# A change to a kernel

A Trainium2 kernel in Tile for eight cores. Each change is traced through the code before it is run; then its result is given, and at the end why.

## The reference

~~~python
import numpy as np
import jax
import jax.numpy as jnp
def _softmax(x, axis=-1):
    return jax.nn.softmax(x, axis=axis)
def _gelu(x):
    return jax.nn.gelu(x, approximate=True)
def _silu(x):
    return jax.nn.silu(x)
def _sigmoid(x):
    return jax.nn.sigmoid(x)
def _layernorm(x, axis=-1, eps=1e-05):
    m = jnp.mean(x, axis=axis, keepdims=True)
    v = jnp.var(x, axis=axis, keepdims=True)
    return (x - m) / jnp.sqrt(v + eps)
def _scatter_add(tgt, idx, src, axis=0):
    return tgt.at[idx].add(src)
def _segment_sum(src, seg, n):
    return jax.ops.segment_sum(src, seg, n)
kernel_name = 'mk_adaln_d1_jaxref_r8_377d10'
def setup_float32(seed: int=0):
    np.random.seed(seed)
    _w = jnp.asarray
    def _L0_attn_setup():
        import jax, jax.numpy as jnp
        import numpy as np
        B, T, C = (4, 512, 128)
        key = jax.random.key(0)
        x = jax.random.normal(key, (B, T, C), dtype=jnp.float32)
        return {'x': x}
    _L0_attn_in = _L0_attn_setup()
    def _L0_ffn_setup():
        import jax, jax.numpy as jnp
        import numpy as np
        B, SEQ, D, E, F = (4, 128, 128, 8, 512)
        CAPACITY = 2
        key = jax.random.key(0)
        ks = jax.random.split(key, 8)
        x = jax.random.normal(ks[0], (B, SEQ, D), jnp.float32)
        gate_weight = jax.random.normal(ks[1], (E, D), jnp.float32) * 0.006
        W1 = jax.random.normal(ks[2], (E, D, F), jnp.float32) * (1.0 / np.sqrt(D))
        b1 = jnp.zeros((E, F), jnp.float32)
        W2 = jax.random.normal(ks[3], (E, F, D), jnp.float32) * (1.0 / np.sqrt(F))
        b2 = jnp.zeros((E, D), jnp.float32)
        Ws1 = jax.random.normal(ks[4], (D, F), jnp.float32) * (1.0 / np.sqrt(D))
        bs1 = jnp.zeros((F,), jnp.float32)
        Ws2 = jax.random.normal(ks[5], (F, D), jnp.float32) * (1.0 / np.sqrt(F))
        bs2 = jnp.zeros((D,), jnp.float32)
        return {'x': x, 'gate_weight': gate_weight, 'W1': W1, 'b1': b1, 'W2': W2, 'b2': b2, 'Ws1': Ws1, 'bs1': bs1, 'Ws2': Ws2, 'bs2': bs2}
    _L0_ffn_in = _L0_ffn_setup()
    _L0_c = _w((lambda *s: np.random.randn(*s).astype(np.float32) * 0.05)(2, 128))
    _L0_wmod = _w((lambda *s: np.random.randn(*s).astype(np.float32) * 0.05)(128, 6 * 128) * 128 ** (-0.5))
    _d = {'L0_attn_x': _L0_attn_in['x'], 'L0_ffn_gate_weight': _L0_ffn_in['gate_weight'], 'L0_ffn_W1': _L0_ffn_in['W1'], 'L0_ffn_b1': _L0_ffn_in['b1'], 'L0_ffn_W2': _L0_ffn_in['W2'], 'L0_ffn_b2': _L0_ffn_in['b2'], 'L0_ffn_Ws1': _L0_ffn_in['Ws1'], 'L0_ffn_bs1': _L0_ffn_in['bs1'], 'L0_ffn_Ws2': _L0_ffn_in['Ws2'], 'L0_ffn_bs2': _L0_ffn_in['bs2'], 'L0_c': _L0_c, 'L0_wmod': _L0_wmod}
    _x0 = _d['L0_attn_x']
    _d['L0_attn_x'] = jax.random.normal(jax.random.fold_in(jax.random.key(0), 1), (2, 2048, 128), dtype=_x0.dtype)
    del _x0
    return _d
def reference_float32(L0_attn_x, L0_ffn_gate_weight, L0_ffn_W1, L0_ffn_b1, L0_ffn_W2, L0_ffn_b2, L0_ffn_Ws1, L0_ffn_bs1, L0_ffn_Ws2, L0_ffn_bs2, L0_c, L0_wmod):
    def _L0_attn_ref(x):
        import jax, jax.numpy as jnp
        import numpy as np
        B, T, C = (4, 512, 128)
        t = x.shape[1]
        tril = jnp.tril(jnp.ones((t, t), dtype=x.dtype))
        wei = jnp.where(tril == 0, -jnp.inf, jnp.zeros((t, t), dtype=x.dtype))
        wei = jax.nn.softmax(wei, axis=-1)
        out = jnp.einsum('ts,bsc->btc', wei, x)
        return out
    def _L0_ffn_ref(x, gate_weight, W1, b1, W2, b2, Ws1, bs1, Ws2, bs2):
        import jax, jax.numpy as jnp
        import numpy as np
        B, SEQ, D, E, F = (4, 128, 128, 8, 512)
        CAPACITY = 2
        Bb, s, Dd = x.shape
        Ee = gate_weight.shape[0]
        xf = x.reshape(-1, Dd)
        S = xf.shape[0]
        logits = xf @ gate_weight.T
        scores = jax.nn.softmax(logits, axis=-1).T
        k = S * CAPACITY
        vals, idx = jax.lax.top_k(scores.reshape(-1), k)
        eidx = idx // S
        tidx = idx % S
        gate = jnp.zeros((Ee, S), x.dtype).at[eidx, tidx].add(vals)
        h = jax.nn.gelu(jnp.einsum('sd,edf->esf', xf, W1) + b1[:, None, :], approximate=True)
        y = jnp.einsum('esf,efd->esd', h, W2) + b2[:, None, :]
        out = jnp.einsum('es,esd->sd', gate, y)
        shared = jax.nn.gelu(xf @ Ws1 + bs1, approximate=True) @ Ws2 + bs2
        out = out + shared
        return out.reshape(Bb, s, Dd)
    x = L0_attn_x
    mod = (_silu(L0_c) @ L0_wmod).reshape(L0_c.shape[0], 6, 1, -1)
    sa, ca, ga, sb, cb, gb = (mod[:, 0], mod[:, 1], mod[:, 2], mod[:, 3], mod[:, 4], mod[:, 5])
    ga = (2 * (ga >= 0) - 1) * jnp.maximum(jnp.abs(ga), 0.25)
    gb = (2 * (gb >= 0) - 1) * jnp.maximum(jnp.abs(gb), 0.25)
    h = _layernorm(x, axis=-1) * (1 + ca) + sa
    x = x + ga * _L0_attn_ref(h)
    h = _layernorm(x, axis=-1) * (1 + cb) + sb
    x = x + gb * _L0_ffn_ref(h, L0_ffn_gate_weight, L0_ffn_W1, L0_ffn_b1, L0_ffn_W2, L0_ffn_b2, L0_ffn_Ws1, L0_ffn_bs1, L0_ffn_Ws2, L0_ffn_bs2)
    return x
_drawn_inputs = setup_float32
def setup_float32(seed=0):
    import zlib
    import numpy as np
    out = dict(_drawn_inputs(seed))
    spreads = {'L0_ffn_b1': (0.0, 2.0),
     'L0_ffn_b2': (0.0, 0.8),
     'L0_ffn_bs1': (0.0, 0.515),
     'L0_ffn_bs2': (0.0, 0.34)}
    factors = {}
    for name, (base, spread) in spreads.items():
        noise = np.random.default_rng([zlib.crc32(name.encode()), seed]).standard_normal(out[name].shape)
        drawn = base * np.exp(spread * noise) if base else spread * noise
        out[name] = jnp.asarray(drawn.astype(out[name].dtype))
    for name, factor in factors.items():
        out[name] = (out[name] * factor).astype(out[name].dtype)
    return out
def setup_inputs():
    return {k: jnp.asarray(v).astype(jnp.bfloat16) for k, v in setup_float32(0).items()}
def reference(**inputs):
    out = reference_float32(**{k: v.astype(jnp.float32) for k, v in inputs.items()})
    return jax.tree.map(lambda v: v.astype(jnp.bfloat16), out)
~~~

## The kernel

This version passes the check below.

~~~python
import numpy as np
import ml_dtypes
from concourse import mybir
import concourse.bass as bass
AF = mybir.ActivationFunctionType
ALU = mybir.AluOpType
AX = mybir.AxisListType
F32 = mybir.dt.float32
BF = mybir.dt.bfloat16
I16 = mybir.dt.int16
T = 512
KTOP = 8192.0
D = 128
E = 8
ALPHA = 0.25
RG = [list(range(8))]
def input_shard_spec():
    return {
        "L0_attn_x": ("core_a", ("core_b", "hbm"), None),
        "L0_c": ("core_a", None),
    }
def _tables():
    bf = ml_dtypes.bfloat16
    p = np.arange(128)
    caus = np.zeros((8, 128, 8, 128), np.float32)
    pref = np.zeros((8, 33, 4, 128), np.float32)
    pref[:, 32] = 1.0
    for r in range(8):
        for j in range(4):
            inv = 1.0 / (512 * (r % 4) + 4 * p + j + 1.0)
            caus[r, :, j, :] = (p[:, None] <= p[None, :]) * inv[None, :]
            caus[r, :, 4 + j, :] = (p[:, None] < p[None, :]) * inv[None, :]
            for s in range(8):
                if s // 4 == r // 4 and s < r:
                    pref[r, s, j, :] = inv
    f32c = np.zeros((128, 196), np.float32)
    f32c[:, :128] = np.eye(128) - 1.0 / 128
    f32c[:, 128:160] = np.repeat(np.eye(32), 4, axis=0)
    f32c[:, 160:192] = np.repeat(np.arange(32)[:, None] > np.arange(32)[None, :], 4, axis=0)
    f32c[:, 192:196] = np.arange(128)[:, None] % 4 == np.arange(4)[None, :]
    cst = np.zeros((128, 520), np.uint16)
    cst[:, :392] = f32c.view(np.uint16)
    cst[:, 392:] = np.eye(128).astype(bf).view(np.uint16)
    return (caus.reshape(8, 128, 1024).astype(bf), pref.reshape(8, 33, 512).astype(bf), cst.view(bf))
def kernel(tc, ins, outs):
    nc = tc.nc
    ET = mybir.EngineType
    caus_np, pref_np, cst_np = _tables()
    caus_d = nc.inline_tensor(caus_np, "tab_caus")
    pref_d = nc.inline_tensor(pref_np, "tab_pref")
    cst_d = nc.inline_tensor(cst_np, "tab_cst")
    with tc.sbuf_pool(name="sb", bufs=1) as sb, tc.sbuf_pool(name="wk", bufs=4) as wk, \
            tc.psum_pool(name="psb", bufs=2) as psb, tc.psum_pool(name="psy", bufs=2) as psy, \
            tc.psum_pool(name="psa", bufs=1) as psa, tc.psum_pool(name="psm", bufs=1) as psm:
        slots = sb.tile([8, 128], BF, name="slots")
        hall = [sb.tile([128, 8, 32], F32, name=f"hall{k}") for k in range(2)]
        every = [sb.tile([128, 8, n * D], BF, name=f"every{k}") for k, n in enumerate((2, 2))]
        with tc.collective(replica_groups=RG, shared_outs=[t[:] for t in (slots, *hall, *every)], sems=6) as cc:
            with tc.manual_schedule(engines={ET.PE, ET.DVE, ET.Activation, ET.SP, ET.Pool}):
                _body(tc, cc, ins, outs, (caus_d, pref_d, cst_d), sb, wk, psb, psy, psa, psm, slots, hall, every)
class _Plan:
    LAT = {"PE": 0.2, "ACT": 0.15, "DVE": 0.13, "Pool": 0.15, "SP": 0.1}
    AHEAD = {"PE": 0.2, "ACT": 0.1, "DVE": 0.3, "Pool": 1.2, "SP": 0.0}
    def __init__(self):
        self.ops = {}
    def add(self, name, eng, dur, prio, fn, deps=(), t0=0.0, tail=0.0):
        assert name not in self.ops
        self.ops[name] = dict(eng=eng, dur=dur, prio=prio, fn=fn, deps=list(deps), t0=t0, tail=tail)
    def run(self):
        left, end, free, order = dict(self.ops), {}, {e: 0.0 for e in self.LAT}, []
        while left:
            best = None
            for eng in self.LAT:
                cand = []
                for n, o in left.items():
                    if o["eng"] == eng and all(d in end for d in o["deps"]):
                        r = o["t0"]
                        for d in o["deps"]:
                            p = self.ops[d]
                            same = p["eng"] == eng and eng in ("PE", "ACT", "Pool") and not p["tail"]
                            r = max(r, end[d] + p["tail"] + (0.0 if same else self.LAT[p["eng"]]))
                        cand.append((max(r, free[eng]), n, o))
                if not cand:
                    continue
                first = min(c[0] for c in cand)
                s, n, o = min((c for c in cand if c[0] <= first + (self.AHEAD[eng] if c[2]["prio"] < 0 else 0.0)),
                              key=lambda c: (c[2]["prio"], c[0]))
                if best is None or s < best[0]:
                    best = (s, n, o)
            s, n, o = best
            end[n] = s + o["dur"]
            free[o["eng"]] = end[n]
            order.append((s, len(order), n))
            del left[n]
        for s, _, n in sorted(order):
            self.ops[n]["fn"]()
        return order
def _after(tc, later, earlier):
    tc.add_manual_dep(later.ins, earlier.ins.name,
                      mybir.DependencyInfo(mybir.DependencyClass.Sync, mybir.DependencyReason.DATA),
                      reason="keep the DMA queues free for the exchange")
def _body(tc, cc, ins, outs, tabs, sb, wk, psb, psy, psa, psm, slots, hall, every):
    nc = tc.nc
    V, S, P, G = nc.vector, nc.scalar, nc.tensor, nc.gpsimd
    x, c, wmod = ins["L0_attn_x"], ins["L0_c"], ins["L0_wmod"]
    caus_d, pref_d, cst_d = tabs
    sem_x, sem_h0, sem_h1, *sem_o = cc.sems
    xt = sb.tile([128, 4, D], BF, name="xt")
    nc.sync.dma_start(out=xt[:], in_=x[0].rearrange("(p j) d -> p j d", j=4))
    cT = sb.tile([128, 1], BF, name="cT")
    nc.scalar.dma_start(out=cT[:], in_=c[:, :].rearrange("o d -> d o"))
    wm = sb.tile([128, 768], BF, name="wm")
    nc.sync.dma_start(out=wm[:], in_=wmod[:, :])
    b1 = sb.tile([128, 4, 512], BF, name="b1")
    G.memset(b1[:].rearrange("p e f -> p (e f)").bitcast(F32), 0.0)
    eps = sb.tile([128, 1], F32, name="eps")
    V.memset(eps[:], 1e-5)
    pre = sb.tile([128, 1], F32, name="pre")
    S.activation(out=pre[:], in_=eps[:], func=AF.Gelu_apprx_tanh)
    ones = sb.tile([128, 512], BF, name="ones")
    V.memset(ones[:], 1.0)
    tiny = sb.tile([128, 1], F32, name="tiny")
    V.memset(tiny[:], 1e-30)
    sg8 = sb.tile([33, 128], BF, name="sg8")
    V.memset(sg8[:], 0.0)
    gw = sb.tile([8, D], BF, name="gw")
    cst = sb.tile([128, 520], BF, name="cst")
    nc.sync.dma_start(out=cst[:], in_=cst_d[:, :])
    nc.sync.dma_start(out=gw[:], in_=ins["L0_ffn_gate_weight"][:, :])
    f32c = cst[:, 0:392].bitcast(F32)
    ident = cst[:, 392:520]
    w1 = [sb.tile([128, n, 512], BF, name=f"w1_{i}") for i, n in enumerate((1, 4, 2, 2))]
    w2 = [sb.tile([128, n, 4, D], BF, name=f"w2_{i}") for i, n in enumerate((1, 4, 4))]
    w1x = lambda e: w1[0][:, 0] if e == 0 else (w1[1][:, e - 1] if e < 5 else w1[2 + (e - 5) // 2][:, (e - 5) % 2])
    w2x = lambda e: w2[0][:, 0] if e == 0 else w2[1 + (e - 1) // 4][:, (e - 1) % 4]
    nc.sync.dma_start(out=w1[2][:], in_=ins["L0_ffn_W1"][4:6].rearrange("e d f -> d e f"))
    pid = nc.sync.partition_id()
    caus = sb.tile([128, 1024], BF, name="caus")
    nc.sync.dma_start(out=caus[:], in_=caus_d[bass.ds(pid, 1), :, :].rearrange("o p f -> (o p) f"))
    pref = sb.tile([33, 512], BF, name="pref")
    nc.sync.dma_start(out=pref[:], in_=pref_d[bass.ds(pid, 1), :, :].rearrange("o p f -> (o p) f"))
    nc.sync.dma_start(out=w1[3][:], in_=ins["L0_ffn_W1"][6:8].rearrange("e d f -> d e f"))
    G.dma_start(out=b1[0:1], in_=ins["L0_ffn_b1"][4:8, :].unsqueeze(0))
    b1t = sb.tile([128, 5, 4], BF, name="b1t")
    nc.scalar.dma_start(out=b1t[:, 0], in_=ins["L0_ffn_bs1"][:].rearrange("(p c) -> p c", c=4))
    nc.scalar.dma_start(out=b1t[:, 1:5], in_=ins["L0_ffn_b1"][0:4, :].rearrange("e (p c) -> p e c", c=4))
    b1c = sb.tile([128, 5, 4], F32, name="b1c")
    iot = sb.tile([128, 32, 4], I16, name="iot")
    G.iota(iot[:], pattern=[[1, 32], [0, 4]], base=0, channel_multiplier=0)
    b2 = sb.tile([33, D], BF, name="b2")
    G.memset(b2[:], 0.0)
    gT = sb.tile([33, 4, 128], BF, name="gT")
    G.memset(gT[:].rearrange("p j t -> p (j t)").bitcast(F32), 0.0)
    G.memset(gT[32:33], 1.0)
    ones32 = sb.tile([128, 128], BF, name="ones32")
    V.memset(ones32[:], 1.0 / (128 * ALPHA))
    onesf = sb.tile([32, 128], F32, name="onesf")
    V.memset(onesf[:], 1.0)
    acc = psa.tile([128, 4, D], F32, name="acc")
    for _ in range(5):
        P.matmul(acc[:], ones[:, 0:128], ones[:], start=True, stop=True)
    st1 = sb.tile([128, 4, 6], F32, name="st1")
    mv1 = sb.tile([128, 4, 2], F32, name="mv1")
    rs1 = sb.tile([128, 2, 4], F32, name="rs1")
    th = sb.tile([128, 1], F32, name="th")
    hc = sb.tile([128, 1], F32, name="hc")
    sil = sb.tile([128, 1], F32, name="sil")
    parts = sb.tile([128, 3], BF, name="parts")
    S.activation(out=th[:], in_=cT[:], func=AF.Tanh, scale=0.5)
    V.bn_stats(out=st1[:, 0], in_=xt[:, 0])
    V.tensor_scalar(out=hc[:], in0=cT[:], scalar1=0.5, scalar2=None, op0=ALU.mult)
    V.scalar_tensor_tensor(out=sil[:], in0=th[:], scalar=1.0, in1=hc[:], op0=ALU.add, op1=ALU.mult)
    V.bn_stats(out=st1[:, 1], in_=xt[:, 1])
    V.tensor_copy(out=parts[:, 0:1], in_=sil[:])
    V.bn_stats(out=st1[:, 2], in_=xt[:, 2])
    V.tensor_tensor(out=parts[:, 1:2], in0=sil[:], in1=parts[:, 0:1], op=ALU.subtract)
    rem = sb.tile([128, 1], F32, name="rem")
    V.tensor_tensor(out=rem[:], in0=sil[:], in1=parts[:, 0:1], op=ALU.subtract)
    V.bn_stats(out=st1[:, 3], in_=xt[:, 3])
    V.tensor_tensor(out=parts[:, 2:3], in0=rem[:], in1=parts[:, 1:2], op=ALU.subtract)
    for j in range(4):
        V.bn_aggr(out=mv1[:, j], in_=st1[:, j])
    S.activation(out=rs1[:, 0], in_=mv1[:, :, 1], func=AF.Sqrt, bias=eps[:], scale=1.0)
    modp = psy.tile([128, 512], F32, name="modp", tag="y")
    for k in range(2):
        P.matmul(modp[:, 0:384], parts[:, k:k + 1].broadcast_to([128, 128]), wm[:, 0:384], start=k == 0, stop=False,
                 skip_group_check=True)
    P.matmul(modp[:, 256:384], parts[:, 2:3].broadcast_to([128, 128]), wm[:, 256:384], start=False, stop=True,
             skip_group_check=True)
    colp = psm.tile([128, 512], F32, name="colp", tag="m")
    for i, base in enumerate((384, 512)):
        for k in range(3):
            P.matmul(colp[:, i:i + 1], wm[:, base:base + 128], parts[:, k:k + 1], start=k == 0, stop=k == 2)
    for k in range(3):
        P.matmul(colp[:, 256:384], parts[:, k:k + 1].broadcast_to([128, 128]), wm[:, 640:768], start=k == 0, stop=k == 2)
    gtp = psy.tile([128, 8], BF, name="gtp", tag="y")
    P.transpose(gtp[:], gw[:], ident[0:8, 0:8])
    gtc = sb.tile([128, 8], BF, name="gtc")
    S.activation(out=gtc[:], in_=gtp[:], func=AF.Copy)
    def gain(bank, name, dt):
        g2 = bank[:, 256:384]
        ab = sb.tile([128, 128], F32, name=name + "a")
        S.activation(out=ab[:], in_=g2, func=AF.Abs)
        sg = sb.tile([128, 128], F32, name=name + "s")
        S.activation(out=sg[:], in_=g2, func=AF.Sign, bias=tiny[:])
        g = sb.tile([128, 128], dt, name=name)
        return g, lambda: V.scalar_tensor_tensor(out=g[:], in0=ab[:], scalar=0.25, in1=sg[:], op0=ALU.max, op1=ALU.mult)
    gab, fa = gain(modp, "ga", F32)
    cols = sb.tile([128, 3], F32, name="cols")
    V.reciprocal(out=rs1[:, 1], in_=rs1[:, 0])
    xn = sb.tile([128, 4, D], BF, name="xn")
    totp = psy.tile([128, 512], F32, name="totp", tag="y")
    def xrow(j):
        V.tensor_scalar(out=xn[:, j], in0=xt[:, j], scalar1=mv1[:, j, 0:1], scalar2=rs1[:, 1, j:j + 1],
                        op0=ALU.subtract, op1=ALU.mult)
        P.matmul(totp[0:1, 0:128], ones[:, 0:1], xn[:, j], start=j == 0, stop=j == 3)
    w1t = sb.tile([128, 4, 512], BF, name="w1t")
    wps = [psb.tile([128, 2, 512], F32, name="wp", tag="big") for _ in range(2)]
    def trb(e):
        P.matmul(wps[(e - 5) // 2][:, (e - 5) % 2], ones32[:], b1[:, e - 5], start=True, stop=False)
    def tra(e):
        P.matmul(wps[(e - 5) // 2][:, (e - 5) % 2], A16[:], w1x(e), start=False, stop=True)
    def ev(e):
        S.activation(out=w1t[:, e - 5], in_=wps[(e - 5) // 2][:, (e - 5) % 2], func=AF.Copy)
    A16 = sb.tile([128, 128], BF, name="A16")
    trb(5)
    xrow(0)
    trb(6)
    V.tensor_scalar(out=cols[:, 0:1], in0=colp[:, 0:1], scalar1=1.0 / (128 * ALPHA), scalar2=None, op0=ALU.mult)
    V.tensor_scalar(out=cols[:, 1:2], in0=colp[:, 1:2], scalar1=1.0, scalar2=None, op0=ALU.add)
    V.tensor_copy(out=cols[:, 2:3], in_=colp[:, 0:1])
    S.activation(out=A16[:], in_=f32c[:, 0:128], func=AF.Identity, scale=cols[:, 1:2], bias=cols[:, 0:1])
    gbb, fb = gain(colp, "gb", BF)
    xrow(1)
    P.matmul(acc[:], ident, xt[:], start=True, stop=False, skip_group_check=True)
    xrow(2)
    fa()
    xrow(3)
    tra(5)
    Gr = sb.tile([128, 128], BF, name="Gr")
    V.scalar_tensor_tensor(out=Gr[:], in0=modp[:, 128:256], scalar=1.0, in1=gab[:], op0=ALU.add, op1=ALU.mult)
    xg = sb.tile([128, 4, D], BF, name="xg")
    spread_g = Gr[:].unsqueeze(1).broadcast_to([128, 2, 128])
    V.tensor_tensor(out=xg[:, 0:2], in0=xn[:, 0:2], in1=spread_g, op=ALU.mult)
    tot = sb.tile([1, 128], BF, name="tot")
    totc = S.activation(out=tot[:], in_=totp[0:1, 0:128], func=AF.Copy)
    cc.remote_dma_broadcast_einops(slots[:], tot[:], remote_sem=sem_x, repeat="R p f -> S (R p) f")
    V.tensor_tensor(out=xg[:, 2:4], in0=xn[:, 2:4], in1=spread_g, op=ALU.mult)
    V.tensor_tensor(out=sg8[32:33], in0=modp[32:33, 0:128], in1=gab[32:33], op=ALU.mult)
    ev(5)
    late = [nc.sync.dma_start(out=w1[0][:, 0], in_=ins["L0_ffn_Ws1"][:, :]),
            nc.sync.dma_start(out=w1[1][:], in_=ins["L0_ffn_W1"][0:4].rearrange("e d f -> d e f")),
            nc.sync.dma_start(out=w2[0][:, 0], in_=ins["L0_ffn_Ws2"][:, :].rearrange("(p c) d -> p c d", c=4)),
            nc.sync.dma_start(out=w2[1][:], in_=ins["L0_ffn_W2"][0:4].rearrange("e (p c) d -> p e c d", c=4)),
            nc.sync.dma_start(out=b2[0:8], in_=ins["L0_ffn_b2"][:, :]),
            nc.sync.dma_start(out=b2[32:33], in_=ins["L0_ffn_bs2"][:].unsqueeze(0)),
            nc.sync.dma_start(out=w2[2][:], in_=ins["L0_ffn_W2"][4:8].rearrange("e (p c) d -> p e c d", c=4))]
    for d in late:
        _after(tc, d, totc)
    for i in range(4):
        for j in range(4):
            m = j if i <= j else 4 + j
            P.matmul(acc[:, j], caus[:, m * 128:(m + 1) * 128], xg[:, i], start=False, stop=False, skip_group_check=True)
    fb()
    tra(6)
    ev(6)
    V.tensor_copy(out=b1c[:], in_=b1t[:])
    cc.wait_inc(sem_x, 16, acquire=[slots[:]])
    V.tensor_tensor(out=sg8[0:8], in0=slots[:], in1=Gr[0:8], op=ALU.mult)
    for j in range(4):
        P.matmul(acc[:, j], pref[:, j * 128:(j + 1) * 128], sg8[:], start=False, stop=True, skip_group_check=True)
    for e in (7, 8):
        trb(e)
        tra(e)
    st2 = sb.tile([128, 4, 6], F32, name="st2")
    mv2 = sb.tile([128, 4, 2], F32, name="mv2")
    rs2 = sb.tile([128, 2, 4], F32, name="rs2")
    z = sb.tile([128, 4, D], BF, name="z")
    zT = sb.tile([128, 4, 128], BF, name="zT")
    hT = sb.tile([128, 4, 128], BF, name="hT")
    zps = [psy.tile([128, 2, 128], BF, name="zp", tag="y") for _ in range(2)]
    for hf in (0, 2):
        for j in (hf, hf + 1):
            V.bn_stats(out=st2[:, j], in_=acc[:, j])
        for j in (hf, hf + 1):
            V.bn_aggr(out=mv2[:, j], in_=st2[:, j])
        S.activation(out=rs2[:, 0, hf:hf + 2], in_=mv2[:, hf:hf + 2, 1], func=AF.Sqrt, bias=eps[:], scale=1.0)
    V.reciprocal(out=rs2[:, 1, 0:2], in_=rs2[:, 0, 0:2])
    ev(7)
    ev(8)
    S.activation(out=pre[:], in_=eps[:], func=AF.Gelu_apprx_tanh)
    def zrow(j):
        V.tensor_scalar(out=z[:, j], in0=acc[:, j], scalar1=mv2[:, j, 0:1], scalar2=rs2[:, 1, j:j + 1],
                        op0=ALU.subtract, op1=ALU.mult)
        busy((5, 1, 1, 1)[j])
        P.transpose(zps[j // 2][:, j % 2], z[:, j], ident)
    warm = psb.tile([128, 2, 512], F32, name="warm", tag="big")
    def busy(n):
        for _ in range(n):
            P.matmul(warm[:, 0], ones[:, 0:128], ones[:], start=True, stop=True)
    def lift(hf):
        V.tensor_scalar(out=hT[:, 2 * hf:2 * hf + 2], in0=zps[hf][:], scalar1=cols[:, 1:2], scalar2=cols[:, 2:3],
                        op0=ALU.mult, op1=ALU.add)
    zrow(0)
    V.reciprocal(out=rs2[:, 1, 2:4], in_=rs2[:, 0, 2:4])
    zrow(1)
    zrow(2)
    zrow(3)
    busy(1)
    lift(0)
    lift(1)
    w2g = sb.tile([128, 9, 4, D], BF, name="w2g")
    b2g = sb.tile([33, D], BF, name="b2g")
    plan = _Plan()
    add = plan.add
    zTf = zT[:].rearrange("p j t -> p (j t)")
    hTf = hT[:].rearrange("p j t -> p (j t)")
    w1c = lambda e, ch: (w1x(e) if e < 5 else w1t[:, e - 5]).rearrange("d (p c) -> d c p", c=4)[:, ch]
    hp_, h_, yp_ = {}, {}, {}
    ys = sb.tile([128, 4, 4, D], BF, name="ys")
    accs = [sb.tile([128, D], F32, name=f"accs{j}") for j in range(4)]
    accb = {j: sb.tile([128, D], F32, name=f"accb{j}") for j in (2, 3)}
    o = sb.tile([128, 4, D], BF, name="o")
    gate = sb.tile([128, 4, 8], F32, name="gate")
    gate16 = sb.tile([128, 4, 8], BF, name="gate16")
    units = {10 + n: [(0, 5 + n), (1, 5 + n)] for n in range(4)}
    units.update({14 + n: [(2 + n // 2, 5 + 2 * (n % 2) + i) for i in range(2)] for n in range(4)})
    members = {4: [10, 11], 5: [12, 13], 6: [14, 15], 7: [16], 8: [17]}
    bank = {u: b for b, us in members.items() for u in us}
    KEPT = (0, 1, 2, 3)
    BY_POOL = (0, 1, 2)
    def upr(e, ch):
        if ch % 2 == 0:
            hp_[e, ch // 2] = psb.tile([128, 2, 512], F32, name="hr2", tag="big")
        P.matmul(hp_[e, ch // 2][:, ch % 2], w1c(e, ch), hTf, start=True, stop=True)
    def actr(e, ch):
        if ch == 0:
            h_[-e] = wk.tile([128, 4, 512], BF, name="hr", tag="hr", bufs=3)
        S.activation(out=h_[-e][:, ch], in_=hp_[e, ch // 2][:, ch % 2], func=AF.Gelu_apprx_tanh, bias=b1c[:, e, ch:ch + 1],
                     scale=1.0)
    def downr(e, j):
        if e and j == 0:
            yp_[e - 1] = psy.tile([128, 4, 128], F32, name="yp", tag="y")
        for ch in range(4):
            hid = h_[-e][:, ch, j * 128:j * 128 + 128]
            if e == 0:
                P.matmul(acc[:, j], hid, w2g[:, 0, ch], start=False, stop=True, skip_group_check=True)
            else:
                P.matmul(yp_[e - 1][:, j], hid, w2g[:, e, ch], start=ch == 0, stop=ch == 3)
    def up(u, part):
        if part == 0:
            hp_[u] = psb.tile([128, 2, 4, 128], F32, name="hp2", tag="big")
        (j0, e0), (j1, e1) = units[u]
        if e0 == e1:
            for ch in (2 * part, 2 * part + 1):
                P.matmul(hp_[u][:].rearrange("p a c t -> p (a c t)")[:, ch * 256:ch * 256 + 256], w1c(e0, ch),
                         zTf[:, j0 * 128:j0 * 128 + 256], start=True, stop=True)
        else:
            for ch in range(4):
                P.matmul(hp_[u][:, part, ch], w1c((e0, e1)[part], ch), zT[:, j0], start=True, stop=True)
    def act(u):
        h_[u] = wk.tile([128, 2, 4, 128], BF, name="h", tag="h")
        S.activation(out=h_[u][:], in_=hp_[u][:], func=AF.Gelu_apprx_tanh)
    def hidden(u, i, ch):
        if units[u][0][1] == units[u][1][1]:
            return h_[u][:].rearrange("p a c t -> p (a c t)")[:, ch * 256 + i * 128:ch * 256 + i * 128 + 128]
        return h_[u][:, i, ch]
    def down(u, i):
        j, e = units[u][i]
        b = bank[u]
        if b not in yp_:
            if b < 8:
                yp_[b] = (psm if b == 6 else psy).tile([128, 4, 128], F32, name="yp", tag="m" if b == 6 else "y")
            else:
                yp_[b] = psb.tile([128, 8, 128], F32, name="ypl", tag="big")
        n = members[b].index(u) * 2 + i
        for ch in range(4):
            P.matmul(yp_[b][:, n], hidden(u, i, ch), w2g[:, e, ch], start=ch == 0, stop=ch == 3)
    def gated(dst, j, e, src, first, last):
        if first == "acc":
            V.scalar_tensor_tensor(out=dst, in0=src, scalar=gate[:, j, e - 1:e], in1=acc[:, j], op0=ALU.mult, op1=ALU.add)
        elif first:
            V.tensor_scalar(out=dst, in0=src, scalar1=gate[:, j, e - 1:e], scalar2=None, op0=ALU.mult)
        else:
            V.scalar_tensor_tensor(out=o[:, j] if last else dst, in0=src, scalar=gate[:, j, e - 1:e],
                                   in1=dst, op0=ALU.mult, op1=ALU.add)
    def merge(j):
        V.tensor_tensor(out=o[:, j], in0=accs[j][:], in1=accb[j][:], op=ALU.add)
    def residual(j):
        V.tensor_tensor(out=accs[j][:], in0=accs[j][:], in1=acc[:, j], op=ALU.add)
    def pool_gate(b):
        g = gate[:, :, b:b + 1].broadcast_to([128, 4, 128])
        G.tensor_tensor(out=ys[:, b], in0=ys[:, b], in1=g, op=ALU.mult)
    def pool_add(b):
        P.matmul(acc[:], ident, ys[:, b], start=False, stop=True, skip_group_check=True)
    def keep(b, i):
        V.tensor_copy(out=ys[:, b, 2 * i:2 * i + 2], in_=yp_[b][:, 2 * i:2 * i + 2])
    def fold(e, eng):
        eng.tensor_tensor(out=w2g[:, e], in0=w2x(e), in1=gbb[:].unsqueeze(1).broadcast_to([128, 4, 128]), op=ALU.mult)
    def foldb():
        G.tensor_tensor(out=b2g[:], in0=b2[:], in1=gbb[0:33], op=ALU.mult)
    def share(k):
        j0, n = ((0, 2), (2, 1), (3, 1))[k]
        e = (every[0][:], every[1][:, :, 0:128], every[1][:, :, 128:256])[k]
        cc.remote_dma_broadcast_einops(e, o[:, j0:j0 + n].rearrange("p j d -> p (j d)"), remote_sem=sem_o[k],
                                       repeat="R p f -> S p R f")
    def store(k):
        for i in ((0,), (1, 2))[k]:
            cc.wait_inc(sem_o[i], 16, acquire=[every[k][:]])
        dst = outs[0][:, :, :].flatten_outer_dims().rearrange("(r p j) d -> p r (j d)", r=8, j=4)
        nc.sync.dma_start(out=dst[:, :, k * 256:k * 256 + 256], in_=every[k][:])
    lgp = psm.tile([128, 4, 8], F32, name="lgp", tag="m")
    for j in range(4):
        if j == 2:
            busy(1)
        P.matmul(lgp[:, j], hT[:, j], gtc[:], start=True, stop=True)
    mx = sb.tile([128, 4], F32, name="mx")
    sh = sb.tile([128, 4, 8], F32, name="sh")
    tnh = sb.tile([128, 4, 8], F32, name="tnh")
    den = sb.tile([128, 4, 8], F32, name="den")
    ex = sb.tile([128, 4, 8], F32, name="ex")
    sm = sb.tile([128, 2, 4], F32, name="sm")
    sc = sb.tile([128, 4, 8], F32, name="sc")
    bc = lambda ap: ap.unsqueeze(2).broadcast_to([128, 4, 8])
    spread = lambda a: a[:].rearrange("p (g c) -> p g c", c=4).unsqueeze(2).broadcast_to([128, 8, 32, 4])
    iota4 = iot[:].unsqueeze(1).broadcast_to([128, 8, 32, 4])
    last = [None]
    def chain(name, eng, dur, fn, tail=0.0):
        add(name, eng, dur, -1, fn, [last[0]] if last[0] else [], tail=tail, t0=0.1)
        last[0] = name
    chain("mx", "DVE", 0.1, lambda: V.tensor_reduce(out=mx[:], in_=lgp[:], axis=AX.X, op=ALU.max))
    chain("sh", "DVE", 0.1, lambda: V.tensor_tensor(out=sh[:], in0=lgp[:], in1=bc(mx[:]), op=ALU.subtract))
    chain("tnh", "ACT", 0.12, lambda: S.activation(out=tnh[:], in_=sh[:], func=AF.Tanh, scale=0.5))
    chain("den", "DVE", 0.09, lambda: V.tensor_scalar(out=den[:], in0=tnh[:], scalar1=-1.0, scalar2=1.0, op0=ALU.mult,
                                                      op1=ALU.add))
    chain("rden", "DVE", 0.27, lambda: V.reciprocal(out=den[:], in_=den[:]))
    chain("ex", "DVE", 0.1, lambda: V.scalar_tensor_tensor(out=ex[:], in0=tnh[:], scalar=1.0, in1=den[:], op0=ALU.add,
                                                           op1=ALU.mult))
    chain("sum", "DVE", 0.1, lambda: V.reduce_sum(out=sm[:, 0], in_=ex[:], axis=AX.X))
    chain("rsum", "DVE", 0.1, lambda: V.reciprocal(out=sm[:, 1], in_=sm[:, 0]))
    u64 = sb.tile([128, 4, 8], F32, name="u64")
    uf = u64[:].rearrange("p j e -> p (j e)")
    chain("u64", "DVE", 0.1, lambda: V.scalar_tensor_tensor(out=u64[:], in0=ex[:], scalar=64.0, in1=bc(sm[:, 1]), op0=ALU.mult,
                                                            op1=ALU.mult))
    small = lambda n, dt: sb.tile([128, 32], dt, name=n)
    a0, b0, a1, b1d, a1s = (small(n, I16) for n in ("a0", "b0", "a1", "b1d", "a1s"))
    f0, f1, f2, hi, w_ = (small(n, F32) for n in ("f0", "f1", "f2", "hi", "w_"))
    hot = [sb.tile([128, 8, 32, 4], BF, name=f"hot{k}") for k in range(4)]
    c32 = sb.tile([128, 1], F32, name="c32")
    c1 = sb.tile([128, 1], F32, name="c1")
    thr = sb.tile([128, 1], F32, name="thr")
    off = lambda name, dur, fn, dep: add(name, "DVE", dur, 0.5, fn, dep)
    sts = V.scalar_tensor_tensor
    chain("a0", "DVE", 0.09, lambda: V.tensor_scalar(out=a0[:], in0=uf, scalar1=-0.5, scalar2=31.0, op0=ALU.add, op1=ALU.min))
    chain("f0", "DVE", 0.1, lambda: V.tensor_tensor(out=f0[:], in0=uf, in1=a0[:], op=ALU.subtract))
    chain("hot0", "DVE", 0.6, lambda: V.tensor_tensor(out=hot[0][:], in0=spread(a0), in1=iota4, op=ALU.is_equal))
    chain("b0", "DVE", 0.09, lambda: V.tensor_scalar(out=b0[:], in0=f0[:], scalar1=32.0, scalar2=-0.5, op0=ALU.mult, op1=ALU.add))
    chain("hot1", "DVE", 0.6, lambda: V.tensor_tensor(out=hot[1][:], in0=spread(b0), in1=iota4, op=ALU.is_ge))
    off("f1", 0.1, lambda: sts(out=f1[:], in0=f0[:], scalar=32.0, in1=b0[:], op0=ALU.mult, op1=ALU.subtract), ["hot1"])
    off("hi", 0.1, lambda: sts(out=hi[:], in0=a0[:], scalar=32.0, in1=b0[:], op0=ALU.mult, op1=ALU.add), ["hot1"])
    off("a1", 0.09, lambda: V.tensor_scalar(out=a1[:], in0=f1[:], scalar1=31.0, scalar2=-0.5, op0=ALU.mult, op1=ALU.add), ["f1"])
    off("f2", 0.1, lambda: sts(out=f2[:], in0=f1[:], scalar=31.0, in1=a1[:], op0=ALU.mult, op1=ALU.subtract), ["a1"])
    off("w_", 0.1, lambda: sts(out=w_[:], in0=hi[:], scalar=32.0, in1=a1[:], op0=ALU.mult, op1=ALU.add), ["a1", "hi"])
    off("b1d", 0.09, lambda: V.tensor_scalar(out=b1d[:], in0=f2[:], scalar1=32.0, scalar2=-0.5, op0=ALU.mult, op1=ALU.add),
        ["f2"])
    off("hot3", 0.6, lambda: V.tensor_tensor(out=hot[3][:], in0=spread(b1d), in1=iota4, op=ALU.is_ge), ["b1d"])
    off("sc", 0.09, lambda: V.tensor_scalar(out=sc[:], in0=u64[:], scalar1=1.0 / 64, scalar2=None, op0=ALU.mult), ["hot1"])
    def rank(k, more=()):
        diag = sb.tile([128, 32, 4], F32, name=f"diag{k}")
        hist = sb.tile([128, 32], F32, name=f"hist{k}")
        hs = sb.tile([128, 32], F32, name=f"hs{k}")
        ge = sb.tile([32, 32], F32, name=f"ge{k}")
        na = sb.tile([32, 1], F32, name=f"na{k}")
        ps = {}
        sem = (sem_h0, sem_h1)[k]
        def count():
            ps["h"] = psm.tile([128, 32, 4], F32, name="hp", tag="m")
            for i in range(8):
                P.matmul(ps["h"][:], hot[2 * k][:, i], hot[2 * k + 1][:, i], start=i == 0, stop=i == 7)
        def cumul():
            ps["c"] = psm.tile([32, 32], F32, name="cp", tag="m")
            P.matmul(ps["c"][:], f32c[:, 128:160], hs[:], start=True, stop=False)
            P.matmul(ps["c"][:], f32c[:, 160:192], hs[:, 0:1].broadcast_to([128, 32]), start=False, stop=True)
        def cell():
            ps["n"] = psm.tile([128, 1], F32, name="np_", tag="m")
            P.matmul(ps["n"][:], onesf[:], na[:], start=True, stop=True)
        def send():
            cc.remote_dma_broadcast_einops(hall[k][:], hist[:], remote_sem=sem, repeat="R p f -> S p R f")
            cc.wait_inc(sem, 16, acquire=[hall[k][:]])
        chain(f"count{k}", "PE", 0.53, count)
        plan.ops[f"count{k}"]["deps"] += list(more)
        chain(f"diag{k}", "DVE", 0.2, lambda: V.tensor_tensor(
            out=diag[:], in0=ps["h"][:], in1=f32c[:, 192:196].unsqueeze(1).broadcast_to([128, 32, 4]), op=ALU.mult))
        chain(f"hist{k}", "DVE", 0.2, lambda: V.reduce_sum(out=hist[:], in_=diag[:], axis=AX.X))
        chain(f"send{k}", "Pool", 0.1, send, tail=0.8)
        chain(f"hs{k}", "DVE", 0.34, lambda: V.reduce_sum(out=hs[:], in_=hall[k][:].rearrange("a s b -> a b s"), axis=AX.X))
        chain(f"cumul{k}", "PE", 0.24, cumul)
        chain(f"ge{k}", "DVE", 0.1, lambda: V.tensor_scalar(out=ge[:], in0=ps["c"][:], scalar1=KTOP, scalar2=None,
                                                            op0=ALU.is_ge, op1=ALU.add, accum_out=na[:]))
        chain(f"cell{k}", "PE", 0.24, cell)
        return ps
    ps0 = rank(0)
    chain("c32", "DVE", 0.07, lambda: V.tensor_scalar(out=c32[:], in0=ps0["n"][:], scalar1=-1.0, scalar2=32.0, op0=ALU.add,
                                                      op1=ALU.mult))
    chain("a1s", "DVE", 0.15, lambda: V.tensor_scalar(out=a1s[:], in0=w_[:], scalar1=c32[:], scalar2=31.0, op0=ALU.subtract,
                                                      op1=ALU.min))
    chain("hot2", "DVE", 0.6, lambda: V.tensor_tensor(out=hot[2][:], in0=spread(a1s), in1=iota4, op=ALU.is_equal))
    plan.ops["a1s"]["deps"].append("w_")
    ps1 = rank(1, ["hot3"])
    off("c1", 0.07, lambda: V.tensor_scalar(out=c1[:], in0=c32[:], scalar1=1.0 / 1024, scalar2=-1.0 / (32 * 992), op0=ALU.mult,
                                            op1=ALU.add), ["c32"])
    chain("thr", "DVE", 0.07, lambda: V.tensor_scalar(out=thr[:], in0=ps1["n"][:], scalar1=1.0 / (32 * 992), scalar2=c1[:],
                                                      op0=ALU.mult, op1=ALU.add))
    plan.ops["thr"]["deps"] += ["c1", "sc"]
    chain("gate", "DVE", 0.16, lambda: sts(out=gate[:], in0=u64[:], scalar=thr[:], in1=sc[:], op0=ALU.is_ge, op1=ALU.mult))
    chain("gate16", "DVE", 0.09, lambda: V.tensor_copy(out=gate16[:], in_=gate[:]))
    gTp_ = {}
    def gturn():
        gTp_[0] = psm.tile([8, 4, 128], BF, name="gTp", tag="m")
        for j in range(4):
            P.transpose(gTp_[0][:, j], gate16[:, j], ident)
    def bias_e():
        for j in range(4):
            P.matmul(acc[:, j], gT[:, j], b2g[:], start=False, stop=True, skip_group_check=True)
    chain("gturn", "PE", 0.3, gturn)
    chain("gTc", "DVE", 0.33, lambda: V.tensor_copy(out=gT[0:8], in_=gTp_[0][:]))
    chain("bias_e", "PE", 0.3, bias_e)
    for e in range(9):
        add(f"fold{e}", "Pool", 1.107, e, lambda e=e: fold(e, G))
        if e == 4:
            add("foldb", "Pool", 0.38, 4.5, foldb)
    for e in range(5):
        for ch in range(4):
            n = 2 * e + ch // 2
            dep = [f"actr{(n - 2) // 2}{2 * ((n - 2) % 2) + 1}"] if n >= 2 else []
            add(f"upr{e}{ch}", "PE", 0.262, n, lambda e=e, ch=ch: upr(e, ch), dep + ([f"upr{e}{ch - 1}"] if ch % 2 else []))
            add(f"actr{e}{ch}", "ACT", 0.571, n, lambda e=e, ch=ch: actr(e, ch),
                [f"upr{e}{ch}"] + ([f"downr{e - 3}3"] if e >= 3 and ch == 0 else []))
        for j in range(4):
            dep = [f"actr{e}{ch}" for ch in range(4)] + [f"fold{e}"] + ([f"downr{e}{j - 1}"] if j else [])
            if e >= 3 and j == 0:
                dep += [f"keep{e - 3}0", f"keep{e - 3}1"]
            add(f"downr{e}{j}", "PE", 0.265, 2 * e + 4.5, lambda e=e, j=j: downr(e, j), dep)
    for hf in range(2):
        add(f"zt{hf}", "DVE", 0.33, 0.6, lambda hf=hf: V.tensor_scalar(
            out=zT[:, 2 * hf:2 * hf + 2], in0=zps[hf][:], scalar1=ALPHA, scalar2=None, op0=ALU.add), t0=1.5)
        plan.ops["downr10"]["deps"].append(f"zt{hf}")
    big = ["actr41", "actr43"]
    for u in range(10, 18):
        for part in range(2):
            add(f"up{u}{part}", "PE", 0.262, u, lambda u=u, part=part: up(u, part), [f"up{u}0"] if part else big[-2:-1])
        add(f"act{u}", "ACT", 0.904, u, lambda u=u: act(u), [f"up{u}1"])
        big.append(f"act{u}")
        b = bank[u]
        for i in range(2):
            j, e = units[u][i]
            dep = [f"act{u}", f"fold{e}"] + ([f"down{u}0"] if i else [])
            dep += {4: ["keep20", "keep21"], 5: ["keep30", "keep31"], 6: ["gTc"], 7: ["free4"], 8: ["act16", "up171"]}[b]
            add(f"down{u}{i}", "PE", 0.265, u + 2.5, lambda u=u, i=i: down(u, i), dep)
    left = {j: [] for j in range(4)}
    pooled = []
    for b in KEPT:
        for i in range(2):
            add(f"keep{b}{i}", "DVE", 0.33, 1, lambda b=b, i=i: keep(b, i), [f"downr{b + 1}3"])
        if b in BY_POOL:
            add(f"pg{b}", "Pool", 1.0, 20 + b, lambda b=b: pool_gate(b), [f"keep{b}0", f"keep{b}1", "gate"])
            add(f"pa{b}", "PE", 0.27, 7, lambda b=b: pool_add(b), [f"pg{b}"])
            pooled.append(f"pa{b}")
        else:
            for j in range(4):
                left[j].append((b + 1, b, j, [f"keep{b}{j // 2}"]))
    for b, us in members.items():
        for m, u in enumerate(us):
            for i in range(2):
                j, e = units[u][i]
                left[j].append((e, b, 2 * m + i, [f"down{us[-1]}1"]))
        add(f"free{b}", "DVE", 0.0, 2 + b, lambda: None, [f"g{j}_{e}" for u in us for j, e in units[u]])
    prev = {}
    for j, row in left.items():
        pb = None
        whole = ["bias_e", f"downr0{j}"] + pooled
        for n, (e, b, pos, dep) in enumerate(row):
            if j < 2 and n == len(row) - 3:
                add(f"res{j}", "DVE", 0.23, 1.8 + b, lambda j=j: residual(j), [prev[j]] + whole)
                prev[j] = f"res{j}"
            side = j >= 2 and e in (4, 6, 8)
            before = pb if side else prev.get(j)
            first = "acc" if side and pb is None else not side and j not in prev
            add(f"g{j}_{e}", "DVE", 0.263, 2 + b + (3 if j >= 2 and b in KEPT else 0),
                lambda j=j, e=e, b=b, pos=pos, n=n, k=len(row), side=side, first=first: gated(
                (accb if side else accs)[j][:], j, e, ys[:, b, pos] if b in KEPT else yp_[b][:, pos], first,
                j < 2 and n == k - 1), dep + ([before] if before else ["gate"]) + (whole if first == "acc" else []))
            if side:
                pb = f"g{j}_{e}"
            else:
                prev[j] = f"g{j}_{e}"
        if j >= 2:
            add(f"mrg{j}", "DVE", 0.2, 1.5 + b, lambda j=j: merge(j), [prev[j], pb])
            prev[j] = f"mrg{j}"
    for k, js in enumerate(((0, 1), (2,), (3,))):
        add(f"share{k}", "Pool", 0.1, -1, lambda k=k: share(k), [prev[j] for j in js])
    add("store0", "SP", 0.1, 0, lambda: store(0), ["share0"])
    add("store1", "SP", 0.1, 0, lambda: store(1), ["share1", "share2"])
    plan.run()
~~~

## The check

Each version is built for the chip and then run in the instruction-level simulator with its race detector on. The run must end, and the outputs must be finite and agree with the reference within bounds. A version can fail by a data race, a semaphore race, a deadlock, NaN or inf, wrong values, a read of memory that it has not written, or a refusal by the build. The simulator fills memory that was never written with NaN and refuses most reads of bytes that still belong to an earlier tile. Tile gives a tile its slot at its first write; tiles of one tag take their slots in the order in which the code first writes them, while other ready work may be reordered; a deadlock over slots is found when the kernel is built. The race detector takes semaphore waits and drains, with what follows from them, as order. Queue order serves between TensorE's matmuls and transposes, except in the row-tile case below; on another engine it does not order a compute instruction's write after an earlier compute instruction's read, whatever the distance. It also counts as data races, when nothing orders them, two engines on one PSUM bank and 32-partition quadrant, reads included; two matmuls from different row tiles of one tiling mode into one bank and quadrant; and two Pool instructions in which different Q7 cores both read or both write the same 16 partitions, the cores being counted from each operand's start partition. A wait on an engine's compute instruction covers its earlier compute instructions. Most reads of SBUF or PSUM bytes last written under another tensor's name are refused, padding included.

## Change 1, to the kernel above

~~~diff
--- before.py
+++ after.py
@@ -338,15 +338,16 @@
             h_[-e] = wk.tile([128, 4, 512], BF, name="hr", tag="hr", bufs=3)
         S.activation(out=h_[-e][:, ch], in_=hp_[e, ch // 2][:, ch % 2], func=AF.Gelu_apprx_tanh, bias=b1c[:, e, ch:ch + 1],
                      scale=1.0)
-    def downr(e, j):
-        if e and j == 0:
+    def downr(e, ch):
+        if e and ch == 0:
             yp_[e - 1] = psy.tile([128, 4, 128], F32, name="yp", tag="y")
-        for ch in range(4):
+        for j in range(4):
             hid = h_[-e][:, ch, j * 128:j * 128 + 128]
             if e == 0:
                 P.matmul(acc[:, j], hid, w2g[:, 0, ch], start=False, stop=True, skip_group_check=True)
             else:
-                P.matmul(yp_[e - 1][:, j], hid, w2g[:, e, ch], start=ch == 0, stop=ch == 3)
+                P.matmul(yp_[e - 1][:, j], hid, w2g[:, e, ch], start=ch + j == 0, stop=ch == 3,
+                             skip_group_check=True)
     def up(u, part):
         if part == 0:
             hp_[u] = psb.tile([128, 2, 4, 128], F32, name="hp2", tag="big")
@@ -536,11 +537,11 @@
             add(f"upr{e}{ch}", "PE", 0.262, n, lambda e=e, ch=ch: upr(e, ch), dep + ([f"upr{e}{ch - 1}"] if ch % 2 else []))
             add(f"actr{e}{ch}", "ACT", 0.571, n, lambda e=e, ch=ch: actr(e, ch),
                 [f"upr{e}{ch}"] + ([f"downr{e - 3}3"] if e >= 3 and ch == 0 else []))
-        for j in range(4):
-            dep = [f"actr{e}{ch}" for ch in range(4)] + [f"fold{e}"] + ([f"downr{e}{j - 1}"] if j else [])
-            if e >= 3 and j == 0:
+        for ch in range(4):
+            dep = [f"actr{e}{ch}", f"fold{e}"] + ([f"downr{e}{ch - 1}"] if ch else [])
+            if e >= 3 and ch == 0:
                 dep += [f"keep{e - 3}0", f"keep{e - 3}1"]
-            add(f"downr{e}{j}", "PE", 0.265, 2 * e + 4.5, lambda e=e, j=j: downr(e, j), dep)
+            add(f"downr{e}{ch}", "PE", 0.265, 2 * e + ch / 2 + 2.2, lambda e=e, ch=ch: downr(e, ch), dep)
     for hf in range(2):
         add(f"zt{hf}", "DVE", 0.33, 0.6, lambda hf=hf: V.tensor_scalar(
             out=zT[:, 2 * hf:2 * hf + 2], in0=zps[hf][:], scalar1=ALPHA, scalar2=None, op0=ALU.add), t0=1.5)
@@ -578,7 +579,7 @@
     prev = {}
     for j, row in left.items():
         pb = None
-        whole = ["bias_e", f"downr0{j}"] + pooled
+        whole = ["bias_e", "downr03"] + pooled
         for n, (e, b, pos, dep) in enumerate(row):
             if j < 2 and n == len(row) - 3:
                 add(f"res{j}", "DVE", 0.23, 1.8 + b, lambda j=j: residual(j), [prev[j]] + whole)
~~~

### Trace

1. The hunks in order.
 - `downr(e, ch)`: the second argument becomes the hidden chunk and the inner loop runs over `j`. It touches `acc` (tag in `psa`), `yp_[e-1]` (`psy`, tag "y", 2 slots), `h_[-e]` (tag "hr", 3 slots) and `w2g`.
 - The `yp` matmul: `start=ch + j == 0`, `stop=ch == 3`, and `skip_group_check=True` is added.
 - The plan: `downr{e}{ch}` now depends on `actr{e}{ch}` alone instead of all four, on `fold{e}`, and on `downr{e}{ch-1}`. Its priority is `2 * e + ch / 2 + 2.2`.
 - `whole`: `downr0{j}` becomes `downr03`.

2. Coverage of the products, e=1. The old order was j outer, ch inner. The new calls are ch=0: j=0..3, up to ch=3: j=0..3. The 16 pairs (ch, j) are the same, each multiplying `h_[-e][:, ch, j*128:j*128+128]` by `w2g[:, e, ch]` into `yp_[e-1][:, j]`. Operand shapes stay 128 x 128 bf16 from SBUF into fp32 PSUM, 128 columns. Nothing is missing or doubled.

3. Do the four interleaved column groups lose their sums? `yp` is [128,4,128] fp32, 2048 bytes, exactly one bank.
 - ch=0, j=0: `start` is True. The Trainium skill's PSUM page says such a matmul clears the written bits of the whole 2 KiB bank over the quadrants written, here all four. Columns 0-127 are overwritten and their bits set.
 - ch=0, j=1: `start` is False; bits of columns 128-255 are clear, so it overwrites and sets them. j=2 and j=3 do likewise.
 - ch=1, j=0: bit set, adds. ch=3, j=3: adds last.

 Had the flag remained `ch == 0`, j=1 would have cleared the bits of j=0, and ch=1 would have overwritten its partial sum. The new expression parses as `(ch + j) == 0`, so only one clear is issued per bank. The groups use disjoint columns over the same full 128 partitions, which is the idiom that page allows.

4. Is stale or NaN PSUM added at j=1..3 of ch=0? Only if a bit is set there. Between the start matmul and those three there is no other instruction into that bank: all four are issued in one `downr(e, 0)` call, and PE writes land in issue order. The earlier `zp` transposes or `totp` contents have their bits cleared by the start. The overwrite therefore does not read old bytes.

5. Can another group's start land in the bank between ch=0 and ch=3? Between these calls PE may issue `upr` or `up` (into `psb`), `count`, `cumul`, `cell`, `gturn` (into `psm`), `pool_add` and `bias_e` (into `acc`), or another expert's `downr`. Each is in a different tile, and live PSUM tiles do not share banks. A second expert's `yp`, for example `yp_[1]` begun before `yp_[0]` ends, has the second "y" slot.

6. e=0 goes into `acc` with `start=False` throughout. Its bits are set by `P.matmul(acc[:], ident, xt[:], start=True, ...)` over all 512 columns, and no later start touches that bank. Sixteen adds in a new order give the same sum up to rounding.

7. Are the "y" slots free? Before the plan both are held by `zps`, last read by `zt0` and `zt1`. The line `plan.ops["downr10"]["deps"].append(f"zt{hf}")` puts both on `downr10`, which is still the call that creates and first writes `yp_[0]`. `downr20` takes the other slot; it follows `actr20` and `fold2`, which lie behind `actr10` and `fold1`.
 - e=3: `downr30` carries `keep00`, `keep01`, which need `downr13`; `yp_[0]` is then complete and copied.
 - e=4: `downr40` carries `keep10`, `keep11`, which need `downr23`.
 - Banks 4, 5, 7 carry `keep2x`, `keep3x`, `free4`, which need `downr33`, `downr43` and later gates.

 No PE instruction that waits for a slot is emitted ahead of the PE instruction whose result frees it, because the plan emits only after dependencies end. No cycle appears.

8. Is `h_` read before it is written, or reused early? `downr{e}{ch}` reads only `[:, ch]`, written by `actr{e}{ch}`, its dependency. It may run while ACT writes `[:, ch+1]`, which are disjoint bytes. For reuse, `actr30` needs `downr03`. That call was formerly the last j and is now the last ch; through the chain it follows `downr00` to `downr02`, so all reads of `h_[0]` precede it. `h_[-e]` and `yp_[e-1]` exist in Python by then: `actr{e}0` creates the former, and `downr{e}0` the latter before `downr{e}1` runs.

9. Do consumers see finished sums? `keep{b}{i}` depends on `downr{b+1}3`, now the call that completes every column with ch=3. `residual(j)` and the "acc" gates depend on `whole`. With the old name `downr0{j}`, j=0 would have stood for ch=0 only, leaving three chunks out; the hunk replaces it with `downr03`, after which all j are complete. Other mentions of `downr` names are `downr10`, `downr{e-3}3` and `downr{b+1}3`, all still present in the plan.

10. PE against DVE on one bank. DVE reads `yp_[b]` only after its last matmul, and Tile's tracking puts a semaphore on that read and on the next write of the slot. `acc` is read by `zrow` before `downr00`; that write-after-read also goes through Tile. All operands start at partition 0 with full height, so no second row tile is involved.

11. Do changed priorities disturb other slots? `upr` keeps its `actr` dependency two pairs back, `up` keeps `big[-2:-1]`, tag "m" is walked by the chain with `gTc` before bank 6, and `ypl` needs `act16` and `up171`. These are explicit dependencies, not results of the priority numbers. Pool's order of folds and sends is the same plan on every core, so the exchanges still meet.

12. Weighing. Every hunk agrees with the others: flags, dependencies, and the name in `whole`. The riskiest new access is the `start=False` matmul into columns 128-511 of a fresh `yp` bank, closed by `start=ch + j == 0` clearing the bank's bits first. What remains is a chance that the builder or simulator objects to such a write; the printed lines do not suggest it. The forecast is a pass.

Verdict before the run: it passes the check (chance of passing: 88 in 100).

### Result

The version passed the check.

## Why change 1 passed

A near version gave wrong values:

~~~text
AssertionError: relative error 2.378553e-02 > 2e-2
assert 0.023785533290951854 < 0.02
~~~

From that version to this one:

~~~diff
--- before.py
+++ after.py
@@ -347,5 +347,6 @@
                 P.matmul(acc[:, j], hid, w2g[:, 0, ch], start=False, stop=True, skip_group_check=True)
             else:
-                P.matmul(yp_[e - 1][:, j], hid, w2g[:, e, ch], start=ch == 0, stop=ch == 3, skip_group_check=True)
+                P.matmul(yp_[e - 1][:, j], hid, w2g[:, e, ch], start=ch + j == 0, stop=ch == 3,
+                             skip_group_check=True)
     def up(u, part):
         if part == 0:
~~~

The riskiest place is the start flag in `downr`. The change puts `ch` outside and `j` inside, so four accumulation groups of 128 columns are open at once in one `yp` tile: 4 x 128 fp32 are 2048 bytes, one PSUM bank. The rule comes from the Trainium skill's PSUM page: a matmul with the start flag clears the written bits of the whole bank over the quadrants it writes, and a later matmul without it overwrites where the bit is clear.

`start=ch + j == 0` issues one such clear per expert. At `ch` 0 the writes for `j` 1 to 3 find clear bits and overwrite; all twelve later matmuls add.

The near version differs only in `start=ch == 0`. There each of the four `ch` 0 matmuls clears the bits of the ones before it, so after `j` 3 only columns 384-511 are marked. At `ch` 1 the columns of `j` 0, 1 and 2 are overwritten and lose their first hidden chunk, for `e` 1 to 4. The values stay finite, which fits the reported relative error of 2.378553e-02 against 2e-2. The message names no tensor; since those lines are the whole difference, the cause is well pinned.

The original loop also used `start=ch == 0`, but finished each `j` before the next began, so a cleared bit was never needed again.

On a chip. No chip run of this version is shown, and a pass in the simulator leaves that open.

The trace in hindsight. Step 3 decided it: it ran the bits by hand and foresaw the near version's loss from `ch == 0`. Step 10 is false in "All operands start at partition 0 with full height": the changed matmuls have 128 rows, but `bias_e`, which also writes `acc`, multiplies `gT[:, j]` by `b2g[:]`, 33 partitions each. They too start at partition 0, and the passing kernel has the same lines. Step 7 orders `downr20` behind `downr10` by their ACT and Pool inputs and leaves out that `downr10` alone also needs `zt0` and `zt1`; either order finds a slot. The pass settles step 12's doubt about how builder and simulator take a `start=False` write to a fresh bank.

To carry over. When a loop swap leaves several accumulation groups open in one PSUM bank and the same quadrants, check that only the first matmul issued there carries the start flag and that the groups use disjoint columns.
